# A change to a kernel

A Trainium2 kernel in raw Bass. Each change is traced through the code before it is run; then its result is given, and at the end why.

## The inputs

The reference program's inputs, by name, type and shape:

~~~text
x: float32 [4, 512, 512]
fside_BxSx1_0: float32 [4, 512, 1]
cond_2048: float32 [4, 512]
L1_cond_ada_w: float32 [512, 3072]
L1_cond_ada_b: float32 [3072]
L1_cond_qkv_w: float32 [512, 6144]
L1_cond_qkv_b: float32 [6144]
L1_cond_out_w: float32 [2048, 512]
L1_cond_out_b: float32 [512]
L1_cond_ffn_w1: float32 [512, 2048]
L1_cond_ffn_b1: float32 [2048]
L1_cond_ffn_w2: float32 [2048, 512]
L1_cond_ffn_b2: float32 [512]
~~~

## The kernel

This version passes the check below. Parts that the changes do not touch are left out, as marked.

~~~python
from contextlib import ExitStack
import numpy as np
import concourse.bass as bass
from concourse import mybir
F32 = mybir.dt.float32
F32R = mybir.dt.float32r
I32 = mybir.dt.int32
U16 = mybir.dt.uint16
BF16 = mybir.dt.bfloat16
F16 = mybir.dt.float16
ALU = mybir.AluOpType
ACT = mybir.ActivationFunctionType
AX = mybir.AxisListType
P = 128
B, T, D = 4, 512, 512
H, DH = 16, 128
F = 2048
KTOP = 5120
EPS = 1e-6
SCALE = DH ** -0.5
C = D // P
NT = T // P
KC = F // P
HALF = 1024
QUAD = 4
NHALF = 48
# ... lines 27 to 31 left out
EXACT = "counts up to 2048 are exact in float16"
FIRST_TOTAL = 5
HEAD_STEPS = H - FIRST_TOTAL
# ... lines 35 to 40 stand in the diff
TOP_BIT = float(1 << (LEVEL - 1))
BIG = float(1 << (LEVEL + 1))
FIRST_V, FIRST_S = 992, 1056
# ... lines 44 to 47 left out
for _name, _n in (("bq", H), ("bk", H), ("bv", H), ("ob", C), ("b1", KC), ("b2", C),
# ... lines 49 to 60 left out
BACK_LAST = 7
# ... lines 62 to 79 left out
def v_half(q, j):
    return j if q == 0 else 4 + 6 * (q - 1) + j
def qk_half(h):
    if h < 2:
        return 2 + h
    if h < 14:
        return 4 + 6 * ((h - 2) // 4) + 2 + (h - 2) % 4
    return 24 + h - 14
def unit_half(unit, j):
    return 22 + j if unit == 0 else NQKV + 2 * unit + j
def rows_half(n):
    at = n - unit_half(8, 0)
    return (at // 2, at % 2) if at >= 0 else None
PLACE = places()
PLACES = [(region, half) for region in range(2) for half in range(2)]
def turns():
    turn, uses = {}, dict.fromkeys(PLACES, 0)
    for n in range(NHALF):
        turn[n] = uses[PLACE[n]]
# ... lines 99 to 101 left out
PRE = tuple([v_half(1, 0), v_half(1, 1)] + [unit_half(u, j) for u in (6, 7, 8, 9) for j in range(2)])
EARLY = 4
ORDER = [n for n in range(EARLY)] + list(PRE) + [n for n in range(EARLY, NHALF) if n not in PRE]
AT = {n: k for k, n in enumerate(ORDER)}
AHEAD = EARLY + len(PRE)
DESKS = 3
# ... lines 108 to 110 left out
def mlp_place(n):
    return ("mlp_in", n // 4, n % 4) if n < KC else ("mlp_out", 0, n - KC)
def is_t0(t):
    return isinstance(t, int) and t == 0
def count_split(t):
# ... lines 116 to 121 stand in the diff
    ctx = ExitStack()
    with ctx:
        here = [(nc.sbuf_base + 31) // 32 * 32]
        def at(name, shape, dt, offset):
            return nc.alloc_sbuf_tensor_at(name, shape, dt, offset=offset)
# ... lines 127 to 145 left out
        act_at = room(2 * KC * T * 4)
# ... lines 147 to 149 left out
        prob = at("prob", [P, NT, T], F32, prob_at)
        xr = at("xr", [P, NT, D], F32, prob_at)
        pt_at = room(2 * NT * T * 4)
        probT = at("probT", [P, 2, NT, T], F32R, pt_at)
        low = at("low", [P, NT * T], F32, pt_at)
        eqm = at("eqm", [P, NT * T], BF16, pt_at + NT * T * 4)
        signs = at("signs", [P, NT * T], BF16, pt_at + NT * T * 6)
        v_at = room(2 * 2 * NT * T * 4)
        v = at("v", [P, 2, 2, NT, QUAD * DH], F32R, v_at)
        yT = at("yT", [P, C, T], F32, v_at)
        gate_row = at("gate_row", [P, 2, D], F32, v_at)
# ... lines 161 to 166 stand in the diff
        passed_at = room(2 * FIRST_S)
        passed_s = at("passed_s", [P, FIRST_S], BF16, passed_at)
        gate_t = at("gate_t", [B * 2 * C, P], F32, passed_at)
        small = new("small", [P, NCOLS], F32)
        ident = new("ident", [P, P], F32)
        ones = new("ones", [P, P], F16)
        minus_half = new("minus_half", [P, P], F16)
        before = new("before", [P, P], F16)
# ... lines 175 to 178 left out
        rowmax = new("rowmax", [P, NT], F32)
        nbias = new("nbias", [P, NT], F32)
        nxmax = new("nxmax", [P, NT], F32)
        nxsum = new("nxsum", [P, NT], F32)
        rowsum = new("rowsum", [P, NT], F32)
        rinv = new("rinv", [P, NT], F32)
# ... lines 185 to 197 left out
        cnt_s = new("cnt_s", [P, 1], F16)
        sign_sum = new("sign_sum", [P, 1], F16)
        far_cand = new("far_cand", [P, 1], F32)
        n_eq = new("n_eq", [P, 1], F16)
        need = new("need", [P, 1], F32)
        table = new("table", [P, 1], F32)
        eps = bounds[:, 3:4]
        factor = new("factor", [P, NT], F32)
# ... lines 206 to 211 stand in the diff
        bank = [ctx.enter_context(nc.psum_tensor(f"bank{i}", [P, 512], F32)) for i in range(8)]
        def total(step):
            return bank[6 if step < HEAD_STEPS else 3]
        def sem(name):
            return ctx.enter_context(nc.semaphore(name))
        small_in, ada_in, xn_in, tb_in = sem("small_in"), sem("ada_in"), sem("xn_in"), sem("tb_in")
        xr_in = sem("xr_in")
        raw_in = [sem("raw_in0"), sem("raw_in1")]
        ident_zero, consts_ready = sem("ident_zero"), sem("consts_ready")
        w_hi, w_ready = sem("w_hi"), sem("w_ready")
        w_saved = {place: sem(f"w_saved{place[0]}{place[1]}") for place in PLACES}
        w_in = {place: sem(f"w_in{place[0]}{place[1]}") for place in PLACES}
        ada_done = sem("ada_done")
# ... lines 225 to 233 stand in the diff
        xt_lo0, xm_first = sem("xt_lo0"), sem("xm_first")
        f_done, g_done, h_hi, h_lo = sem("f_done"), sem("g_done"), sem("h_hi"), sem("h_lo")
        gates_turned, gates_copied = sem("gates_turned"), sem("gates_copied")
        y2_half, y2_tile, gated_ready, rows_saved, row_in = (sem("y2_half"), sem("y2_tile"), sem("gated_ready"),
                                                             sem("rows_saved"), sem("row_in"))
        xmax_ready, xexp_done, adj_ready, diag_done = (sem("xmax_ready"), sem("xexp_done"),
                                                       sem("adj_ready"), sem("diag_done"))
        cand_ready, counted_v, counted_s, total_ready = (sem("cand_ready"), sem("counted_v"),
                                                         sem("counted_s"), sem("total_ready"))
        ties_counted, ranks_ready, xm_ready = sem("ties_counted"), sem("ranks_ready"), sem("xm_ready")
        low_scaled = sem("low_scaled")
        signs_summed, far_ready = sem("signs_summed"), sem("far_ready")
        ada_raw, ada_ready = sem("ada_raw"), sem("ada_ready")
        x0_in = [sem(f"x0_in{i}") for i in range(NT)]
        y_added, y2_added = sem("y_added"), sem("y2_added")
        out_stored = sem("out_stored")
        waits_met = sem("waits_met")
# ... lines 251 to 256 left out
        def wait_apart(eng, signal, value):
            eng.wait_ge(signal, value)
            eng.sem_inc(waits_met, 1)
        desk_saved = [sem(f"desk_saved{i}") for i in range(DESKS)]
        def desk(k):
            turn = (k - EARLY) % DESKS
            if turn == 2:
                return qk[:, :, :, :].rearrange("p a s t -> p (a s t)").rearrange("p (s n) -> p s n", s=2)
            at = turn * 2 * HALF
# ... lines 266 to 280 left out
        def _(sp):
# ... lines 282 to 288 left out
            def load_raw(lo, hi, saves=True):
                for k in range(lo, hi):
                    if k >= 2:
                        sp.wait_ge(w_ready, k - 1)
                    by = rows_half(ORDER[k])
                    if by is None:
                        sp.dma_start(wraw[:, k % 2, :], weights[ORDER[k]]).then_inc(raw_in[k % 2], 16)
                    else:
                        at = (by[0] % 2 * 4 + 2 * by[1]) * P
                        sp.dma_start(wraw[:, k % 2, :].rearrange("p (u n) -> p u n", u=C),
                                     by_rows[by[0] // 2][:, :, at:at + 2 * P]).then_inc(raw_in[k % 2], 16)
                    if k >= EARLY + 2 and saves:
                        save_split(k - 2)
            def load_ahead(n, freed, count):
                wait_apart(sp, freed, count)
                sp.wait_ge(w_saved[PLACE[n]], 16 * before_in_place(n, ORDER[:EARLY] + ORDER[AHEAD:]))
                sp.dma_start(w_place(n), scratch[n]).then_inc(w_in[PLACE[n]], 16)
            def load_split(b, n, freed, count):
                wait_apart(sp, freed, count)
                sp.dma_start(w_place(n), scratch[n]).then_inc(w_in[PLACE[n]], 16)
# ... lines 309 to 314 left out
            def load_qk(b, h):
                if h >= 2:
                    load_split(b, qk_half(h), k_done, b * H + (h - 1))
                else:
                    load_split(b, qk_half(h), y2_tile, b * OUT_TILES)
            def load_unit_half(b, u, half):
                n = unit_half(u, half)
                if u == 0:
                    load_split(b, n, v_done, b * H + H)
# ... lines 324 to 330 stand in the diff
                    load_split(b, n, f_done, b * KC + 4 * (u - 5))
                else:
                    load_split(b, n, y2_half, b * OUT_HALVES + (2 * (u - 10) + half + 1))
# ... lines 334 to 336 left out
            def load_x(b):
                sp.dma_start(rank, seq(x_seq, b)).then_inc(xn_in, 16)
                row = cond[b:b + 1, :] if isinstance(b, int) else cond[bass.ds(b, 1), :]
                sp.dma_start(tb[:, :], row.to_broadcast([P, T])).then_inc(tb_in, 16)
            def load_x_again(b):
                sp.dma_start(xr[:, :, :].rearrange("p i d -> p (i d)"), seq(x_seq, b)).then_inc(xr_in, 16)
            def store(b):
                wait_apart(sp, y2_added, (b + 1) * OUT_TILES)
                sp.dma_start(seq(out_seq, b), x2[:, :, :].rearrange("p i d -> p (i d)"))\
                    .then_inc(out_stored, 16)
            def store_tile(t):
                wait_apart(sp, y2_added, (B - 1) * OUT_TILES + t + 1)
                sp.dma_start(out[B - 1].rearrange("(p i) d -> p i d", p=P)[:, t, :], x2[:, t, :])\
                    .then_inc(out_stored, 16)
            def save_gate_rows():
                wait_apart(sp, gates_copied, 1)
                sp.dma_start(gate_rows, gate_t[:, :]).then_inc(rows_saved, 16)
            def load_gate_row(b):
                wait_apart(sp, y_added, b + 1)
# ... lines 356 to 361 stand in the diff
                    save_split(k)
                wait_apart(sp, xm_ready, 1)
                load_x(1)
                save_gate_rows()
                for i in range(DESKS):
                    sp.wait_ge(desk_saved[i], 16 * len(range(i, len(PRE), DESKS)))
# ... lines 368 to 377 stand in the diff
                            save_split(AT[unit_half(5, half)])
                    elif u == 8:
                        load_raw(AT[unit_half(10, 0)], AT[unit_half(10, 0)] + 2, saves=False)
                    for half in range(2):
                        load_ahead(unit_half(u, half), f_done, 4 * (u - 5))
                sp.wait_ge(rows_saved, 16)
                load_gate_row(0)
                load_raw(AT[unit_half(10, 0)] + 2, NHALF)
                save_split(NHALF - 2)
                save_split(NHALF - 1)
                for place in PLACES:
                    sp.wait_ge(w_saved[place], 16 * w_credit(place))
            def sequence(b, last=False):
                load_v(b, 0)
                load_qk(b, 0)
                load_qk(b, 1)
                store(b - 1)
                if not last:
# ... lines 396 to 411 stand in the diff
                load_unit_half(b, 3, 1)
                for u in range(4, 9):
                    load_unit(b, u)
# ... lines 415 to 417 left out
            sp.sem_inc(out_stored, STORE_CREDIT)
            for place in PLACES:
                sp.sem_inc(w_in[place], 16 * w_credit(place))
            for i in range(NT):
                sp.dma_start(rank[:, i * T:(i + 1) * T], x_seq[0][:, i * T:(i + 1) * T]).then_inc(x0_in[i], 16)
            sp.wait_ge(x0_in[NT - 1], 16)
            load_raw(0, 2)
            for c in range(C):
                sp.dma_start(adaw[:, c, :], ada_w[c * P:(c + 1) * P, :]).then_inc(ada_in, 16)
# ... lines 427 to 435 left out
        def _(pool):
# ... lines 437 to 451 left out
            def clear_diagonal(t, *tiles):
                for i in tiles:
                    wait_apart(pool, adj_ready, t * NT + i + 1)
                    nc.gpsimd.affine_select(out=adj[:, i, :], in_=adj[:, i, :], compare_op=ALU.not_equal,
                                            fill=minus_inf, base=-i, pattern=[[1, T]],
                                            channel_multiplier=-NT).then_inc(diag_done, 1)
            def split_lo(k):
                region, half = PLACE[ORDER[k]]
                span = slice(half * HALF, (half + 1) * HALF)
                pool.wait_ge(w_hi, k + 1)
                nc.gpsimd.tensor_tensor(w[:, region, 1, span], wraw[:, k % 2, :],
                                        w[:, region, 0, span].bitcast(F32), ALU.subtract)\
                    .then_inc(w_ready, 1)
# ... lines 465 to 478 left out
            def split_on_desk(k):
                if k == HOLD:
                    wait_apart(pool, cand_ready, LEVEL + 1)
                turn = (k - EARLY) // DESKS
# ... lines 483 to 487 left out
                nc.gpsimd.tensor_tensor(desk(k)[:, 1, :], wraw[:, k % 2, :], desk(k)[:, 0, :].bitcast(F32),
                                        ALU.subtract).then_inc(w_ready, 1)
            def finish_modulation():
# ... lines 491 to 495 left out
                pool.drain()
# ... lines 497 to 499 left out
                pool.drain()
                nc.gpsimd.tensor_copy(ada1[:, :], ada[:, 0:2 * C, 0]).then_inc(ada_ready, 1)
                b2 = small[:, COLS["b2"][0]:COLS["b2"][1]]
                gate2 = ada[:, 5 * C:6 * C, :].rearrange("p c b -> p b c")
                nc.gpsimd.tensor_copy(gates[:, :, 0, :], gate2).then_inc(gated_ready, 1)
# ... lines 505 to 518 stand in the diff
            for k in range(EARLY):
                split_early(k)
            for k in range(EARLY, AHEAD):
                split_on_desk(k)
# ... lines 523 to 530 stand in the diff
            def topk_exp(t):
                for i in range(NT):
                    act_e.wait_ge(xmax_ready, t * NT + (i + 1))
                    nc.scalar.activation(adj[:, i, :], adj[:, i, :], ACT.Exp, bias=nxmax[:, i:i + 1],
                                         accum_out=nxsum[:, i:i + 1]).then_inc(xexp_done, 1)
            def topk_count(t, step):
                at = count_split(t)
                src = keys16[:, at:, 1] if step < LEVEL else low[:, at:]
                if t == 1 and step == 0:
                    act_e.wait_ge(rows_saved, 16)
                act_e.wait_ge(cand_ready, t * (STEPS + 1) + (step + 1))
# ... lines 542 to 544 left out
            def topk_sides(t):
                act_e.wait_ge(cand_ready, t * (STEPS + 1) + STEPS + 1)
# ... lines 547 to 549 left out
                nc.scalar.mul(far_cand[:, :], cand[:, :], -FAR / unit(t, LEVEL)).then_inc(far_ready, 1)
# ... lines 551 to 567 left out
            def split_hi(b, n, freed, count):
                if not is_first(b) or AT[n] < AHEAD:
                    return
                region, half = PLACE[n]
                act_e.wait_ge(freed, count)
                k = AT[n]
                if TURN[n]:
                    act_e.wait_ge(w_saved[PLACE[n]], 16 * before_in_place(n, ORDER[:EARLY] + ORDER[AHEAD:]))
                act_e.wait_ge(raw_in[k % 2], 16 * (k // 2 + 1))
                nc.scalar.copy(w[:, region, 0, half * HALF:(half + 1) * HALF], wraw[:, k % 2, :])\
                    .then_inc(w_hi, 1)
            def split_v(b, q, *halves_of_it):
                for j in halves_of_it or (0, 1):
                    if q:
                        split_hi(b, v_half(q, j), v_done, b * H + QUAD * q)
                    else:
                        split_hi(b, v_half(q, j), y2_half, b * OUT_HALVES - 1 + j)
            def split_qk(b, h):
                if h >= 2:
                    split_hi(b, qk_half(h), k_done, b * H + (h - 1))
                else:
                    split_hi(b, qk_half(h), y2_tile, b * OUT_TILES)
            def split_unit(b, u, *halves_of_it):
                for half in halves_of_it or (0, 1):
                    n = unit_half(u, half)
                    if u == 0:
# ... lines 594 to 599 stand in the diff
                        split_hi(b, n, f_done, b * KC + 4 * (u - 5))
                    else:
                        split_hi(b, n, y2_half, b * OUT_HALVES + (2 * (u - 10) + half + 1))
            def v_part(b, idx):
                act_e.wait_ge(v_done, b * H + (idx + 1))
                if b and idx == 0:
# ... lines 606 to 613 stand in the diff
                                     bias=col("bq", h))\
                    .then_inc(q_hi, 1)
                act_e.wait_ge(k_done, b * H + (h + 1))
                nc.scalar.activation(qk[:, 1, 0, :], bank[5 if h else 2][:, :], ACT.Identity,
# ... lines 618 to 638 stand in the diff
                    v_part(b, h + QUAD)
# ... lines 640 to 649 stand in the diff
                elif h == 11:
                    split_unit(b, 0, half)
            def sequence(b, last=False):
                split_qk(b, 0)
                split_qk(b, 1)
                for idx in range(3):
# ... lines 656 to 662 stand in the diff
                def next_count(place):
                    step = SLOTS.get(place)
                    if not last and step is not None:
                        if step + 1 < STEPS:
                            topk_count(b + 1, step + 1)
                        else:
                            topk_sides(b + 1)
# ... lines 670 to 675 stand in the diff
                        split_unit(b, 3, r // 2)
                    next_count(("out", 2, r))
                split_unit(b, 4)
# ... lines 679 to 683 left out
                for n in range(KC + GELU_LAG):
# ... lines 685 to 688 left out
                    act_e.wait_ge(f_done, b * KC + (f + 1))
                    if f >= 4:
                        act_e.wait_ge(h_lo, b * KC + (f - 3))
                    bk = bank[BANKS["mlp_in"][f]]
# ... lines 693 to 744 left out
        def _(dve):
            V = nc.vector
# ... lines 747 to 849 left out
            def take_moments(lo, hi, parts):
                dve.drain()
                for i in range(lo, hi):
                    ins = V.bn_aggr(meanvar[:, i, :], stats[:, i, 0:parts, :].rearrange("p a s -> p (a s)"))
# ... lines 854 to 857 left out
                dve.drain()
            def scale_rows(k, src, lo, hi):
                dve.wait_ge(std_ready, k + 1)
                V.reciprocal(rstd[:, lo:hi], std[:, lo:hi])
                dve.drain()
                V.tensor_tensor(newt[:, lo:hi], rstd[:, lo:hi], rstd[:, lo:hi], ALU.mult)
                dve.drain()
                V.scalar_tensor_tensor(newt[:, lo:hi], newt[:, lo:hi], -0.5, var[:, lo:hi], ALU.mult, ALU.mult)
                dve.drain()
                V.scalar_tensor_tensor(rstd[:, lo:hi], newt[:, lo:hi], 1.5, rstd[:, lo:hi], ALU.add, ALU.mult)
                dve.drain()
                for i in range(lo, hi):
                    V.tensor_scalar(z[:, i, :], src[:, i, :], meanvar[:, i, 0:1], rstd[:, i:i + 1],
                                    ALU.subtract, ALU.mult).then_inc(z_ready, 1)
            def modulate_lo(k, rows=slice(0, T), done=xt_lo):
                for c in range(C):
                    dve.wait_ge(xt_full, k * C + (c + 1))
                    dve.wait_ge(xt_hi, k * C + (c + 1))
                    V.tensor_tensor(xT[:, 1, c, rows], tmp[:, c, rows], xT[:, 0, c, rows].bitcast(F32),
                                    ALU.subtract).then_inc(done, 1)
# ... lines 878 to 885 stand in the diff
                dve.wait_ge(q_hi, b * H + (h + 1))
                biased_lo(qk[:, 0, 1, :], bank[4 if h else 1][:, :], col("bq", h), qk[:, 0, 0, :]).then_inc(q_lo, 1)
                dve.wait_ge(k_hi, b * H + (h + 1))
                biased_lo(qk[:, 1, 1, :], bank[5 if h else 2][:, :], col("bk", h), qk[:, 1, 0, :]).then_inc(k_lo, 1)
            def topk_under_head(t, h):
# ... lines 891 to 897 left out
                elif h == 3:
                    topk_keys(t, 1, 3)
                elif h == 4:
                    topk_keys(t, 3, NT)
                    start_level(t, 0)
# ... lines 903 to 935 stand in the diff
                V.tensor_scalar(yT[:, u, rows], bk[:, rows], col(bias, u), gates[:, u:u + 1],
                                ALU.add, ALU.mult).then_inc(gated, 1)
            def hidden_lo(b, f):
                dve.wait_ge(h_hi, b * KC + (f + 1))
                V.tensor_tensor(act[:, 1, f, :], tmp[:, f % 4, :], act[:, 0, f, :].bitcast(F32),
                                ALU.subtract).then_inc(h_lo, 1)
            def sequence(b, last=False):
# ... lines 943 to 951 left out
                def step_at(place):
                    if not last and place in SLOTS:
                        topk_step(b + 1, SLOTS[place])
# ... lines 955 to 958 left out
                def mlp_finish(t):
                    bk = bank[BANKS["mlp_out"][t]]
                    dve.wait_ge(y2_tile, b * OUT_TILES + (t + 1))
                    V.tensor_tensor(bk[:, :], bk[:, :], gate_row[:, 0, :], ALU.mult)
                    dve.drain()
                    V.tensor_tensor(x2[:, t, :], x2[:, t, :], bk[:, :], ALU.add).then_inc(y2_added, 1)
                def add_gated_bias():
# ... lines 966 to 968 left out
                    dve.drain()
                def add_back(u, base, bk, lo=0, hi=NT):
                    part = slice(u * P, (u + 1) * P)
                    return V.tensor_tensor(x2[:, lo:hi, part], base[:, lo:hi, part],
                                           bank[bk][:, 0:(hi - lo) * P].rearrange("p (i j) -> p i j", i=hi - lo),
                                           ALU.add)
                def attn_add(u, half=0):
                    dve.wait_ge(y_back, b * Y_PIECES + (u + 1 + half))
                    if u < C - 1:
# ... lines 978 to 985 stand in the diff
                    if r in (1, 2):
                        attn_add(r - 1)
# ... lines 988 to 991 left out
                dve.drain()
# ... lines 993 to 996 left out
                dve.drain()
# ... lines 998 to 1004 left out
                dve.drain()
# ... lines 1006 to 1051 left out
        def _(pe):
# ... lines 1053 to 1074 left out
            def transpose_z(k, tiles=range(NT), chunks=range(C)):
                for i in tiles:
                    pe.wait_ge(z_ready, k * NT + (i + 1))
                    for c in chunks:
                        ins = pe.transpose(bank[c][:, i * P:(i + 1) * P], z[:, i, c * P:(c + 1) * P], ident[:, :])
                        if i == tiles[-1]:
                            ins.then_inc(zt_done, 1)
            def v_mm(bk, m, c):
                part, rows = slice(c * T, (c + 1) * T), slice(m * P, (m + 1) * P)
                return mm3(bk[:, :], xT[:, 0, c, rows], xT[:, 1, c, rows], w[:, 0, 0, part], w[:, 0, 1, part],
                           c == 0, c == C - 1)
            def first_v_tiles(b):
                for c in range(C):
# ... lines 1088 to 1096 left out
                    for m in range(NT - 1):
                        ins = pe.matmul(bank[4 + m][:, :], xT[:, 1, c, m * P:(m + 1) * P], w[:, 0, 0, part],
# ... lines 1099 to 1101 left out
            def v_tiles_by_rows():
# ... lines 1103 to 1113 left out
                for c in range(C):
                    part = slice(c * T, (c + 1) * T)
                    pe.wait_ge(xt_lo, c + 1)
                    for m in range(NT // 2):
                        ins = pe.matmul(bank[4 + m][:, :], xT[:, 1, c, m * P:(m + 1) * P], w[:, 0, 0, part],
# ... lines 1119 to 1121 left out
                for c in range(C):
                    pe.wait_ge(xt_hi, C + c + 1)
                    pe.wait_ge(xt_lo, C + c + 1)
                    ins = v_mm(bank[6], NT // 2, c)
                ins.then_inc(v_done, 1)
            def v_tile(b, idx):
                q, m = idx // 4, idx % 4
                if idx >= QUAD:
                    pe.wait_ge(v_lo, b * H + idx)
                for c in range(C):
                    if m == 0 and c % 2 == 0:
                        w_wait(pe, b, v_half(q, c // 2))
                    ins = v_mm(bank[7], m, c)
                ins.then_inc(v_done, 1)
            def qk_proj(b, h):
                w_wait(pe, b, qk_half(h))
                for which, done in ((0, q_done), (1, k_done)):
                    bk = bank[(4 if h else 1) + which]
                    if h == 1:
                        pe.wait_ge(v_lo, b * H + (which + 1))
                    for c in range(C):
                        part = slice((h % 2) * HALF + c * 2 * P + which * P, (h % 2) * HALF + c * 2 * P + which * P + P)
                        ins = mm3(bk[:, :], w[:, 1, 0, part], w[:, 1, 1, part], xT[:, 0, c, :], xT[:, 1, c, :],
                                  c == 0, c == C - 1)
                    ins.then_inc(done, 1)
# ... lines 1147 to 1184 stand in the diff
                ins.then_inc(pv_done, 1)
            def transpose_back(b, u, gated, back, tiles=range(NT), half=0):
                pe.wait_ge(gated, b * Y_PIECES + (u + 1 + half))
                for i in tiles:
                    bk, at = (BACK_LAST, i - NT // 2) if half else (u, i)
                    ins = pe.transpose(bank[bk][:, at * P:(at + 1) * P], yT[:, u, i * P:(i + 1) * P], ident[:, :])
                ins.then_inc(back, 1)
            def wide(b, phase, u, lo, hi, done, rows=slice(0, T), half=0):
# ... lines 1193 to 1199 stand in the diff
                              act[:, 0, kc, rows], act[:, 1, kc, rows], kc == 0, kc == KC - 1)
                    if kc == KC - 1:
                        ins.then_inc(done, 1)
            def mlp_out(b, last):
                def out_mm(t, kc):
                    region, half = PLACE[unit_half(8 + kc // 4, kc % 4 // 2)]
                    rows = slice(t * P, (t + 1) * P)
                    parts = w[:, region, :, half * HALF:(half + 1) * HALF].rearrange("p a (u k n) -> p a u k n", u=C, k=2)
                    return mm3(bank[BANKS["mlp_out"][t]][:, :], act[:, 0, kc, rows], act[:, 1, kc, rows],
                               parts[:, 0, :, kc % 2, :], parts[:, 1, :, kc % 2, :], kc == 0, kc == KC - 1)
                for kc in range(0, KC - 4, 2):
                    w_wait(pe, b, unit_half(8 + kc // 4, kc % 4 // 2))
                    pe.wait_ge(h_lo, b * KC + (kc + 2))
                    for t in range(OUT_TILES):
                        if kc == 0:
                            pe.wait_ge(h_hi, b * KC + mlp_in_users(BANKS["mlp_out"][t]))
                        out_mm(t, kc)
                        ins = out_mm(t, kc + 1)
                        if t == OUT_TILES - 1:
                            ins.then_inc(y2_half, 1)
# ... lines 1220 to 1224 left out
                for t in range(OUT_TILES):
                    for kc in range(KC - 4, KC):
                        ins = out_mm(t, kc)
                    ins.then_inc(y2_tile, 1)
                    between(b, ("mlp_out", 3, t), last)
            def between(b, place, last):
                if last:
                    return
                if place in SLOTS:
                    take_total(b + 1, SLOTS[place])
                if place == RANK_SLOT:
                    take_ranks(b + 1)
                if place == LN1_SLOT:
                    transpose_z(b * 2 + 2)
            def mlp_in(b, last):
# ... lines 1240 to 1252 left out
                for half in range(2):
                    for c in range(C):
# ... lines 1255 to 1271 left out
                        for f in range(4):
                            ins = mm_lo(f, c, ROWS[half])
# ... lines 1274 to 1276 left out
                for f in range(4, KC):
                    if mlp_in_users(BANKS["mlp_in"][f], f):
                        pe.wait_ge(h_hi, b * KC + mlp_in_users(BANKS["mlp_in"][f], f))
                    for c in range(C):
                        if f % 4 == 0 and c % 2 == 0:
                            w_wait(pe, b, unit_half(4 + f // 4, c // 2))
                        ins = mm(f, c)
                    ins.then_inc(f_done, 1)
                    between(b, ("mlp_in", f // 4, f % 4), last)
            def sequence(b, first=False, last=False):
# ... lines 1287 to 1291 left out
                qk_proj(b, 0)
                if not first:
                    pe.wait_ge(y2_added, b * OUT_TILES)
# ... lines 1295 to 1307 stand in the diff
                wide(b, "out", 3, 0, KC, y_done, ROWS[0])
                transpose_back(b, 2, y_gated, y_back)
                wide(b, "out", 3, 0, 2, y_done, ROWS[1], 1)
                transpose_back(b, 3, y_gated, y_back, range(0, NT // 2))
                wide(b, "out", 3, 2, KC, y_done, ROWS[1], 1)
# ... lines 1313 to 1318 left out
            for step in range(STEPS):
# ... lines 1320 to 1323 left out
                if step >= ADA_STEP:
                    m = step - ADA_STEP
                    for c in range(C):
                        ins = pe.matmul(bank[0][:, m * B:(m + 1) * B], adaw[:, c, m * P:(m + 1) * P],
# ... lines 1328 to 1342 left out
def _half_units(qkv_w, out_w, w1, w2):
# ... lines 1344 to 1347 left out
    halves = np.empty((NHALF, P, HALF), qkv_w.dtype)
    for h in range(H):
        one = np.concatenate([q[:, :, h * DH:(h + 1) * DH], q[:, :, n + h * DH:n + (h + 1) * DH]], axis=2)
        halves[qk_half(h)] = pack(one)
    for g in range(H // QUAD):
        one = pack(q[:, :, 2 * n + g * QUAD * DH:2 * n + (g + 1) * QUAD * DH])
        halves[v_half(g, 0)], halves[v_half(g, 1)] = one[:, :HALF], one[:, HALF:]
# ... lines 1355 to 1385 left out
~~~

## The check

Each version is built for the chip and then run in the instruction-level simulator with its race detector on. The run must end, and the outputs must be finite and agree with the reference within bounds. A version can fail by a data race, a semaphore race, a deadlock, NaN or inf, wrong values, a read of memory that it has not written, or a refusal by the build. The simulator fills memory that was never written with NaN and refuses most reads of bytes that still belong to an earlier tile.

## Change 1, to the kernel above

~~~diff
--- before.py
+++ after.py
@@ -35,6 +35,9 @@
 ROWS = (slice(0, T // 2), slice(T // 2, T))
 Y_PIECES = C + 1
 LNS = 3
+PAIRS = NT // 2
+TURNED_IN_V = 13
+P_UP, V_DOWN = float(2.0 ** 15), float(2.0 ** -15)
 BANKS = {"out": (7, 4, 5, 6, 7), "mlp_out": (4, 5, 6, 7), "mlp_in": (4, 5, 6, 7, 0, 1, 2, 4, 5, 0, 1, 6, 7, 2, 0, 1)}
 def mlp_in_users(bank, before=KC):
     return 1 + max((f for f in range(before) if BANKS["mlp_in"][f] == bank), default=-1)
@@ -116,6 +119,15 @@
     return FIRST_V if is_t0(t) else NCOUNT
 def unit(t, step):
     return UNIT if is_t0(t) and step >= LEVEL else 1.0
+def first_splits(h):
+    halves = [qk_half(h + 2)] if h + 2 < H else [unit_half(1, h + 2 - H)]
+    if h in (3, 7):
+        halves += [v_half(h // QUAD + 2, 0), v_half(h // QUAD + 2, 1)]
+    elif h == 11:
+        halves += [unit_half(0, 0), unit_half(0, 1)]
+    elif h == H - 1:
+        halves += [unit_half(2, 0), unit_half(2, 1)]
+    return halves
 def is_first(b):
     return isinstance(b, int) and b == 0
 def block_kernel(nc, x, cond, weights, ada_w, cols, out):
@@ -161,6 +173,9 @@
         z = at("z", [P, NT, D], F32, v_at + 8192)
         x2 = at("x2", [P, NT, D], F32, v_at + 16384)
         tmp = at("tmp", [P, 4, T], F32, v_at + 24576)
+        homes = ((act_at + (KC - NT) * T * 4, act_at + (2 * KC - NT) * T * 4), (v_at, v_at + 2 * NT * T * 2))
+        halves16 = [at(f"halves16_{n}", [P, NT, 2, T], F16, home[0]) for n, home in enumerate(homes)]
+        turned16 = [at(f"turned16_{n}", [P, NT, 2 * NT, P], F16, home[1]) for n, home in enumerate(homes)]
         tb = new("tb", [P, T], F32)
         flip = tb[:, :].bitcast(I32)
         passed_v = tb[:, :].bitcast(BF16)
@@ -206,6 +221,10 @@
         gates = new("gates", [P, B, 2, C], F32)
         def col(name, i):
             return small[:, COLS[name][0] + i:COLS[name][0] + i + 1]
+        def halves_of(h):
+            return halves16[h >= TURNED_IN_V]
+        def turned_of(h):
+            return turned16[h >= TURNED_IN_V]
         scratch = nc.dram_tensor("split_weights", (NHALF, P, 2, HALF), F32, kind="Internal").ap()
         gate_rows = nc.dram_tensor("gate_rows", (B * 2 * C, P), F32, kind="Internal").ap()
         by_rows = weights[unit_half(8, 0):unit_half(8, 0) + 8].rearrange("(u j) p n -> j p u n", j=2)
@@ -225,9 +244,9 @@
         q_done, k_done, v_done, pv_done = sem("q_done"), sem("k_done"), sem("v_done"), sem("pv_done")
         q_hi, k_hi, v_hi, o_hi = sem("q_hi"), sem("k_hi"), sem("v_hi"), sem("o_hi")
         q_lo, k_lo, v_lo, o_lo = sem("q_lo"), sem("k_lo"), sem("v_lo"), sem("o_lo")
-        scores, nbias_ready, exp_done, prob_ready = (sem("scores"), sem("nbias_ready"),
-                                                     sem("exp_done"), sem("prob_ready"))
-        pt_done, pt_hi, pt_lo = sem("pt_done"), sem("pt_hi"), sem("pt_lo")
+        scores, nbias_ready, exp_done = sem("scores"), sem("nbias_ready"), sem("exp_done")
+        rinv_ready, p16_hi, p16_lo = sem("rinv_ready"), sem("p16_hi"), sem("p16_lo")
+        turned_in, widened = [sem("turned_in0"), sem("turned_in1")], sem("widened")
         y_done, y_gated, y_back = sem("y_done"), sem("y_gated"), sem("y_back")
         var_ready, std_ready, z_ready = sem("var_ready"), sem("std_ready"), sem("z_ready")
         zt_done, xt_full, xt_hi, xt_lo = sem("zt_done"), sem("xt_full"), sem("xt_hi"), sem("xt_lo")
@@ -324,7 +343,7 @@
                 elif u == 1:
                     load_split(b, n, k_done, b * H + (H - 1 + half))
                 elif u in (2, 3) and half == 0:
-                    load_split(b, n, pv_done, b * H + (H - 1 + u - 2))
+                    load_split(b, n, pv_done, b * H + (H - 2 if u == 2 else H))
                 elif u < 6:
                     load_split(b, n, y_done, b * Y_PIECES + (u - 1 if u < 5 else Y_PIECES))
                 elif u < 10:
@@ -356,6 +375,16 @@
                 rows = gate_rows.rearrange("(b k) p -> b (k p)", b=B)
                 sp.dma_start(gate_row[:, :, :].rearrange("p k d -> p (k d)"), rows[b:b + 1].to_broadcast([P, 2 * D]))\
                     .then_inc(row_in, 16)
+            def turn(b, h):
+                k = b * H + h
+                for pair in range(PAIRS):
+                    if k:
+                        wait_apart(sp, widened, (k - 1) * PAIRS + pair + 1)
+                    wait_apart(sp, p16_lo, k * NT + 2 * (pair + 1))
+                    sp.dma_start_transpose(
+                        turned_of(h)[:, 2 * pair:2 * pair + 2, :, :].rearrange("p i n t -> p (i n) t"),
+                        halves_of(h)[:, 2 * pair:2 * pair + 2, :, :].rearrange("p i a s -> p (i a s)"))\
+                        .then_inc(turned_in[pair], 16)
             def first_sequence():
                 load_raw(2, AHEAD + 2)
                 for k in range(EARLY):
@@ -368,10 +397,14 @@
                 for n in PRE:
                     if n in (v_half(1, 0), v_half(1, 1)):
                         load_ahead(n, v_done, QUAD)
-                load_raw(AHEAD + 2, AT[unit_half(3, 0)])
-                wait_apart(sp, pt_done, H * NT)
-                load_x_again(1)
-                load_raw(AT[unit_half(3, 0)], AT[unit_half(10, 0)])
+                at = AHEAD
+                for h in range(H):
+                    turn(0, h)
+                    if h == H - 1:
+                        load_x_again(1)
+                    load_raw(at + 2, at + 2 + len(first_splits(h)))
+                    at += len(first_splits(h))
+                load_raw(at + 2, AT[unit_half(10, 0)])
                 for u in (6, 7, 8, 9):
                     if u == 7:
                         for half in range(2):
@@ -396,16 +429,20 @@
                     wait_apart(sp, xm_ready, b + 1)
                     load_x(b + 1)
                 for h in range(2, H):
+                    if h >= 3:
+                        turn(b, h - 3)
                     if h % QUAD == 2 and h < 14:
                         load_v(b, h // QUAD + 1)
                     if h == 14:
                         load_unit(b, 0)
                     load_qk(b, h)
+                turn(b, H - 3)
                 load_unit_half(b, 1, 0)
+                turn(b, H - 2)
                 load_unit_half(b, 1, 1)
                 load_unit_half(b, 2, 0)
+                turn(b, H - 1)
                 if not last:
-                    wait_apart(sp, pt_done, b * (H * NT) + H * NT)
                     load_x_again(b + 1)
                 load_unit_half(b, 3, 0)
                 load_unit_half(b, 2, 1)
@@ -505,14 +542,30 @@
                 nc.gpsimd.tensor_tensor(gates[:, :, 1, :], gate2, b2.unsqueeze(1).to_broadcast([P, B, C]), ALU.mult)\
                     .then_inc(gated_ready, 1)
             def first_sequence():
-                for k in range(AHEAD, NHALF):
-                    if ORDER[k] == qk_half(4):
-                        clear_diagonal(1, 0, 1)
-                    if ORDER[k] == qk_half(5):
-                        clear_diagonal(1, 2, 3)
+                at = AHEAD
+                for h in range(H):
+                    n = len(first_splits(h))
+                    for k in range(at, at + max(1, n - 1)):
+                        split_lo(k)
+                    widen(0, h)
+                    for k in range(at + max(1, n - 1), at + n):
+                        split_lo(k)
+                    at += n
+                    if h < 2:
+                        clear_diagonal(1, 2 * h, 2 * h + 1)
+                for k in range(at, NHALF):
                     if ORDER[k] == unit_half(5, 0):
                         first_rows_lo(0)
                     split_lo(k)
+            def widen(b, h):
+                k = b * H + h
+                for pair in range(PAIRS):
+                    wait_apart(pool, turned_in[pair], 16 * (k + 1))
+                    pool.wait_ge(pv_done, b * H + h)
+                    rows = slice(2 * pair * P, 2 * (pair + 1) * P)
+                    nc.gpsimd.tensor_copy(
+                        probT[:, :, :, rows].rearrange("p a j (i t) -> p i (a j) t", i=2),
+                        turned_of(h)[:, 2 * pair:2 * pair + 2, :, :]).then_inc(widened, 1)
             clear_diagonal(0, *range(NT))
             pool.wait_ge(cand_ready, 1)
             scale_low()
@@ -523,8 +576,10 @@
             finish_modulation()
             first_sequence()
             for b in range(1, B):
-                if b < B - 1:
-                    clear_diagonal(b + 1, *range(NT))
+                for h in range(H):
+                    widen(b, h)
+                    if b < B - 1 and h < 2:
+                        clear_diagonal(b + 1, 2 * h, 2 * h + 1)
                 first_rows_lo(b)
         @block.scalar
         def _(act_e):
@@ -594,6 +649,8 @@
                         split_hi(b, n, v_done, b * H + H)
                     elif u == 1:
                         split_hi(b, n, k_done, b * H + H)
+                    elif u in (2, 3) and half == 0:
+                        split_hi(b, n, pv_done, b * H + (H - 2 if u == 2 else H))
                     elif u < 6:
                         split_hi(b, n, y_done, b * Y_PIECES + (u - 1 if u < 5 else Y_PIECES))
                     elif u < 10:
@@ -606,8 +663,10 @@
                     act_e.wait_ge(y2_added, b * OUT_TILES)
                 if idx == QUAD:
                     act_e.wait_ge(out_stored, b * 16 + STORE_CREDIT)
+                if b and idx in (2 * QUAD, 3 * QUAD):
+                    act_e.wait_ge(pv_done, b * H + idx - QUAD)
                 bk = bank[4 + idx] if idx < 4 else bank[7]
-                nc.scalar.copy(v[:, (idx // 4) % 2, 0, idx % 4, :], bk[:, :]).then_inc(v_hi, 1)
+                nc.scalar.mul(v[:, (idx // 4) % 2, 0, idx % 4, :], bk[:, :], V_DOWN).then_inc(v_hi, 1)
             def qk_part(b, h):
                 act_e.wait_ge(q_done, b * H + (h + 1))
                 nc.scalar.activation(qk[:, 0, 0, :], bank[4 if h else 1][:, :], ACT.Identity,
@@ -618,21 +677,23 @@
                                      bias=col("bk", h))\
                     .then_inc(k_hi, 1)
             def head(b, h, last):
+                k = b * H + h
                 for i in range(NT):
-                    if h == 0 and i == 1:
-                        split_v(b, 1, 1)
                     act_e.wait_ge(nbias_ready, b * (H * NT) + (h * NT + i + 1))
                     nc.scalar.activation(prob[:, i, :], bank[i][:, :], ACT.Exp, bias=nbias[:, i:i + 1],
                                          scale=SCALE, accum_out=rowsum[:, i:i + 1]).then_inc(exp_done, 1)
+                if k:
+                    for pair in range(PAIRS):
+                        act_e.wait_ge(turned_in[pair], 16 * k)
+                for i in range(NT):
+                    act_e.wait_ge(rinv_ready, k * PAIRS + i // 2 + 1)
+                    nc.scalar.mul(halves_of(h)[:, i, 0, :], prob[:, i, :], rinv[:, i:i + 1]).then_inc(p16_hi, 1)
                 if h + 1 < H:
                     qk_part(b, h + 1)
                 if h + 2 < H:
                     split_qk(b, h + 2)
                 else:
                     split_unit(b, 1, h - (H - 2))
-                for j in range(NT):
-                    act_e.wait_ge(pt_done, b * (H * NT) + (h * NT + j + 1))
-                    nc.scalar.copy(probT[:, 0, j, :], bank[j][:, :]).then_inc(pt_hi, 1)
                 if FIRST_TOTAL <= h + 1 and not last:
                     topk_count(b + 1, h + 1 - FIRST_TOTAL)
                 if h + QUAD < H:
@@ -640,10 +701,13 @@
                 if h == 0 and not last:
                     topk_exp(b + 1)
                 refill(b, h, 0)
+                if h:
+                    o_part(b, h - 1)
+                refill(b, h, 1)
+            def o_part(b, h):
                 act_e.wait_ge(pv_done, b * H + (h + 1))
                 nc.scalar.activation(act[:, 0, h, :], bank[6][:, :], ACT.Identity, bias=col("bv", h))\
                     .then_inc(o_hi, 1)
-                refill(b, h, 1)
             def refill(b, h, half):
                 if h in (3, 7):
                     split_v(b, h // QUAD + 2, half)
@@ -656,7 +720,6 @@
                     v_part(b, idx)
                 qk_part(b, 0)
                 nc.scalar.activation(table[:, :], ident[:, 0:1], ACT.Exp)
-                split_v(b, 1, 0)
                 v_part(b, 3)
                 for h in range(H):
                     head(b, h, last)
@@ -670,6 +733,7 @@
                 split_unit(b, 2, 0)
                 next_count(("out", 1, 2))
                 next_count(("out", 1, 3))
+                o_part(b, H - 1)
                 split_unit(b, 2, 1)
                 for r in range(4):
                     if r % 2 == 0:
@@ -878,8 +942,9 @@
             def v_part(b, idx):
                 dve.wait_ge(v_hi, b * H + (idx + 1))
                 bk = bank[4 + idx] if idx < 4 else bank[7]
-                V.tensor_tensor(v[:, (idx // 4) % 2, 1, idx % 4, :], bk[:, :],
-                                v[:, (idx // 4) % 2, 0, idx % 4, :].bitcast(F32), ALU.subtract).then_inc(v_lo, 1)
+                V.scalar_tensor_tensor(v[:, (idx // 4) % 2, 1, idx % 4, :], bk[:, :], V_DOWN,
+                                       v[:, (idx // 4) % 2, 0, idx % 4, :].bitcast(F32), ALU.mult, ALU.subtract)\
+                    .then_inc(v_lo, 1)
             def biased_lo(dst, src, bias, hi):
                 return V.scalar_tensor_tensor(dst, src, bias, hi.bitcast(F32), ALU.add, ALU.subtract)
             def qk_part(b, h):
@@ -903,33 +968,36 @@
                 elif h >= FIRST_TOTAL:
                     count(t, h + 1 - FIRST_TOTAL)
             def head(b, h, last):
-                tile = h * NT
-                for i in range(NT + 1):
-                    if i < NT:
-                        dve.wait_ge(scores, b * (H * NT) + (tile + i + 1))
-                        V.reduce_max(rowmax[:, i:i + 1], bank[i][:, :], AX.X)
-                    if i:
-                        dve.wait_ge(exp_done, b * (H * NT) + (tile + i))
-                        V.reciprocal(rinv[:, i - 1:i], rowsum[:, i - 1:i])
+                k = b * H + h
+                for i in range(NT):
+                    dve.wait_ge(scores, b * (H * NT) + (h * NT + i + 1))
+                    V.reduce_max(rowmax[:, i:i + 1], bank[i][:, :], AX.X)
                     dve.drain()
-                    if i < NT:
-                        V.tensor_scalar(nbias[:, i:i + 1], rowmax[:, i:i + 1], -SCALE, None, ALU.mult)\
-                            .then_inc(nbias_ready, 1)
-                    if i:
-                        V.tensor_scalar(prob[:, i - 1, :], prob[:, i - 1, :], rinv[:, i - 1:i], None, ALU.mult)\
-                            .then_inc(prob_ready, 1)
+                    V.tensor_scalar(nbias[:, i:i + 1], rowmax[:, i:i + 1], -SCALE, None, ALU.mult)\
+                        .then_inc(nbias_ready, 1)
                 if FIRST_TOTAL <= h and not last:
                     topk_move(b + 1, h - FIRST_TOTAL)
+                for pair in range(PAIRS):
+                    two = slice(2 * pair, 2 * pair + 2)
+                    dve.wait_ge(exp_done, b * (H * NT) + h * NT + 2 * pair + 2)
+                    V.tensor_scalar(rowsum[:, two], rowsum[:, two], 1.0 / P_UP, None, ALU.mult)
+                    dve.drain()
+                    V.reciprocal(rinv[:, two], rowsum[:, two]).then_inc(rinv_ready, 1)
+                dve.drain()
+                for i in range(NT):
+                    dve.wait_ge(p16_hi, k * NT + i + 1)
+                    V.scalar_tensor_tensor(halves_of(h)[:, i, 1, :], prob[:, i, :], rinv[:, i:i + 1],
+                                           halves_of(h)[:, i, 0, :], ALU.mult, ALU.subtract).then_inc(p16_lo, 1)
                 if h + 1 < H:
                     qk_part(b, h + 1)
-                for j in range(NT):
-                    dve.wait_ge(pt_hi, b * (H * NT) + (tile + j + 1))
-                    V.tensor_tensor(probT[:, 1, j, :], bank[j][:, :], probT[:, 0, j, :].bitcast(F32),
-                                    ALU.subtract).then_inc(pt_lo, 1)
+                dve.drain()
                 if not last:
                     topk_under_head(b + 1, h)
                 if h + QUAD < H:
                     v_part(b, h + QUAD)
+                if h:
+                    o_part(b, h - 1)
+            def o_part(b, h):
                 dve.wait_ge(o_hi, b * H + (h + 1))
                 biased_lo(act[:, 1, h, :], bank[6][:, :], col("bv", h), act[:, 0, h, :]).then_inc(o_lo, 1)
             def gate(gated, u, bias, gates, bk, rows=slice(0, T)):
@@ -978,8 +1046,9 @@
                         return add_back(u, xm, u)
                     return add_back(u, xm, BACK_LAST if half else u, half * NT // 2, (half + 1) * NT // 2)
                 step_at(("out", 1, 2))
+                step_at(("out", 1, 3))
+                o_part(b, H - 1)
                 attn_gate(0)
-                step_at(("out", 1, 3))
                 attn_gate(1)
                 for r in range(4):
                     step_at(("out", 2, r))
@@ -1147,38 +1216,37 @@
             def head(b, h, last):
                 pe.wait_ge(q_lo, b * H + (h + 1))
                 pe.wait_ge(k_lo, b * H + (h + 1))
+                if h:
+                    pe.wait_ge(exp_done, b * (H * NT) + h * NT)
                 for i in range(NT):
                     rows = slice(i * P, (i + 1) * P)
                     mm3(bank[i][:, :], qk[:, 0, 0, rows], qk[:, 0, 1, rows], qk[:, 1, 0, :], qk[:, 1, 1, :],
                         True, True).then_inc(scores, 1)
                 step = h - FIRST_TOTAL
                 if 0 <= step < HEAD_STEPS and not last:
-                    pe.wait_ge(o_lo, b * H + (h + 1))
+                    pe.wait_ge(o_lo, b * H + h)
                     take_total(b + 1, step)
                 if h + 1 < H:
                     qk_proj(b, h + 1)
-                if h == H - 1:
-                    wide(b, "out", 0, 9, KC - 1, y_done)
-                    wide(b, "out", 1, 0, 6, y_done)
-                pe.wait_ge(prob_ready, b * (H * NT) + (h * NT + NT))
-                for j in range(NT):
-                    for i in range(NT):
-                        ins = pe.transpose(bank[j][:, i * P:(i + 1) * P], prob[:, i, j * P:(j + 1) * P], ident[:, :])
-                    ins.then_inc(pt_done, 1)
                 if h + QUAD < H:
                     v_tile(b, h + QUAD)
                 elif h < H - 1:
+                    if h == H - QUAD:
+                        pe.wait_ge(v_lo, b * H + H)
                     wide(b, "out", 0, 3 * (h + QUAD - H), 3 * (h + QUAD - H) + 3, y_done)
                 else:
-                    wide(b, "out", 1, 6, 8, y_done)
+                    wide(b, "out", 0, 9, KC - 2, y_done)
+                if h:
+                    attend(b, h - 1, step if not last else -1)
+            def attend(b, h, step):
                 q, m = h // QUAD, h % QUAD
                 if m == 0:
                     pe.wait_ge(v_lo, b * H + 4 * (q + 1))
                 pe.wait_ge(o_lo, b * H + (h + 1))
-                if 0 <= step < HEAD_STEPS and not last:
+                if 0 <= step < HEAD_STEPS:
                     pe.wait_ge(cand_ready, (b + 1) * (STEPS + 1) + (step + 2))
+                pe.wait_ge(widened, (b * H + h + 1) * PAIRS)
                 for j in range(NT):
-                    pe.wait_ge(pt_lo, b * (H * NT) + (h * NT + j + 1))
                     part = slice(m * P, (m + 1) * P)
                     ins = mm3(bank[6][:, :], v[:, q % 2, 0, j, part], v[:, q % 2, 1, j, part],
                               probT[:, 0, j, :], probT[:, 1, j, :], j == 0, j == NT - 1)
@@ -1193,7 +1261,7 @@
                 for kc in range(lo, hi):
                     if kc % 8 == 0:
                         w_wait(pe, b, unit_half(u, kc // 8))
-                    if kc >= KC - 2:
+                    if kc >= KC - 3:
                         pe.wait_ge(o_lo, b * H + (kc + 2))
                     part = slice(kc * P, (kc + 1) * P)
                     ins = mm3(bank[BANKS[phase][u + half]][:, rows], w[:, u % 2, 0, part], w[:, u % 2, 1, part],
@@ -1295,13 +1363,20 @@
                 v_tile(b, 3)
                 for h in range(H):
                     head(b, h, last)
-                wide(b, "out", 1, 8, 10, y_done)
+                wide(b, "out", 1, 0, 6, y_done)
+                pe.wait_ge(exp_done, b * (H * NT) + H * NT)
+                between(b, ("out", 1, 2), last)
+                wide(b, "out", 1, 6, 12, y_done)
+                between(b, ("out", 1, 3), last)
+                wide(b, "out", 1, 12, KC - 1, y_done)
+                wide(b, "out", 0, KC - 2, KC - 1, y_done)
+                attend(b, H - 1, -1)
+                wide(b, "out", 2, 0, 3, y_done)
                 wide(b, "out", 0, KC - 1, KC, y_done)
-                between(b, ("out", 1, 2), last)
-                wide(b, "out", 1, 10, KC, y_done)
-                between(b, ("out", 1, 3), last)
+                wide(b, "out", 1, KC - 1, KC, y_done)
+                parts = (3, 6, 10, 13, KC)
                 for r in range(4):
-                    wide(b, "out", 2, 4 * r, 4 * r + 4, y_done)
+                    wide(b, "out", 2, parts[r], parts[r + 1], y_done)
                     if r < 2:
                         transpose_back(b, r, y_gated, y_back)
                     between(b, ("out", 2, r), last)
~~~

### Trace

1. The diff in order.
- Constants PAIRS=2, TURNED_IN_V=13, and P_UP/V_DOWN = 2^15/2^-15. New `first_splits`.
- `halves16`/`turned16`, F16, overlaid on `act` and `v`. Semaphores `rinv_ready`, `p16_hi`, `p16_lo`, `turned_in`, `widened` replace `prob_ready` and `pt_*`.
- SP: unit 2/3 waits, `turn`, raw loads interleaved with turns.
- Pool: `widen`, splits per head, and `clear_diagonal` two tiles at a time.
- ScalarE: V_DOWN, a new `pv_done` wait in `v_part`, halves in `head`, `o_part` one head late, `split_v(b, 1, ..)` gone.
- VectorE: scaled `v` low part, paired reciprocals, low halves, late `o_part`.
- PE: transposes gone, `attend(h-1)` at the end of `head(h)`, output projection reordered, KC-3 threshold.

2. Overlays. Each F16 tile is 4·2·512·2 = 8192 bytes. Home 0 starts at `act_at` + 12·2048, which is `act[:,0,12..15]`, and its turned tile is `act[:,1,12..15]`. Does `o_part(12)` overwrite live halves? It waits for `pv_done` 13, hence `attend(12)`, which waited for `widened` 26. Both the DMA read and the Pool read are over. Home 1 is `v[:,0,0]` and `v[:,0,1]`, used from head 13. ScalarE ran `o_part(11)` in head 12 and so saw `pv_done` 12, the last reader of slot 0 quarter 2. Closed.

3. Transpose indices. `turned[p,i,(a j),t]` = `halves[t,i,a,j·128+p]`, and `widen` puts it at `probT[p,a,j,i·128+t]`, the same place as the old transposes. (a j) merges, since 4·512 = 2048. The data is 2-byte, the destination is SBUF, and there are 128 partitions on SP. All transposes come from the SP stream, so the Trainium skill's corruption between transposing streams in its DMA page does not arise. Each pair has its own semaphore.

4. Scaling. `rowsum`·2^-15 then reciprocal gives 2^15/sum. Halves reach at most 32768, below float16's limit. `v` high and low are both scaled by 2^-15, so the product is right and `bv` is added unscaled. Values hold.

5. `prob`, `rinv` and the halves. Next head's Exp waits for `nbias_ready`, issued by VectorE after its low-half reads and drains. `rinv` is rewritten only after all four `p16_hi`. Halves are rewritten after `turned_in` reaches 16·k. `load_x_again` follows `turn(.,15)`, whose waits cover all four `p16_lo`. Closed.

6. First-sequence counts. AHEAD = 14. Heads 0..2 split indices 14..16; head 3 splits 17, 18, 19 (`qk_half(5)`, `v_half(2,0)`, `v_half(2,1)`); head 11 splits 29..31; head 15 splits 35..37. `at` ends at 38 = AT[unit 3, half 0], matching Pool's final range. For head 3, Pool splits 17 and 18, widens head 3, then splits 19. ScalarE makes the high part of 19 after `o_part(2)`, `pv_done` 3. Of Pool's widenings, `attend(2)` needs only `widen(2)`. No cycle.

7. Bank 6 and `o_lo`. `kc=15` waits for 17, so the count carries one credit. `take_total` in head h waits for b·H+h, meaning `o_part(h-2)` is done; the last bank 6 user is `attend(h-2)`. `attend(h-1)` then waits for `cand_ready` step+2, which `topk_move` supplies. Bank 3 at step 11 follows the `exp_done` wait for all 16 heads. Kc 13 in head 15 waits for 15. Unit 0 in bank 7 waits for `v_lo` 16. Closed.

8. The two slots of `v`. The old head waited for `pv_done` h+1 before ending, so head 3's attention was complete before head 4's `v_part(8)`. That order now moves. In PE `head(0,4)`: scores, `qk_proj(5)`, `v_tile(0,8)`, then `attend(0,3)`. In ScalarE `head(0,4)`: Exp, halves, `qk_part(5)`, `split_qk(6)`, `topk_count(1,0)`, `v_part(0,8)`, and only later `o_part(3)` with `pv_done` 4. `v_part(8)` writes `v[:,0,0,0,:]`, since (8//4)%2 = 0. `attend(3)` reads `v[:,0,0,j,384:512]`, with j=0 in that row.

9. Which wait orders them? The new one is `if b and idx in (2 * QUAD, 3 * QUAD): act_e.wait_ge(pv_done, b * H + idx - QUAD)`. For b=1 it waits for 16+4 and closes the hazard. For b=0 it is skipped. The only direct wait left is `v_done` 9, raised by `v_tile(8)`, which PE issues before `attend(3)`.

10. Could another chain close b=0? `turned_in` 64 needs `turn(0,3)`: `widened` of head 2 and `p16_lo` of head 3. `split_qk(6)` needs `k_done` 5, raw index 20 (after `w_ready` 19) and an older save. `v_tile(8)` needs `w_ready` for index 19, issued behind `widen(0,3)`, whose wait is `pv_done` ≥ 3, covering attends 0..2 only. `topk_count(1,0)` waits for `rows_saved` and `cand_ready`; on VectorE `start_level` in head 4 comes before `o_part(3)`. The waiters printed for the fourth `pv_done` are `widen(0,4)` and `o_part(3)`; neither precedes `v_part(8)`. The bodies of the top-k helpers are left out, but none needs attention output by any printed line.

11. VectorE's low part `v[:,0,1,0,:]` waits for `v_hi` 9 alone, so it has the same gap. Head 8 repeats it: `v_part(0,12)` writes slot 1 row 0 while `attend(0,7)` may still read it.

12. Are the readers perhaps always finished? `attend(3)` starts after `v_tile(8)` and still runs four groups of three matmuls, while ScalarE may begin upon `v_done` 9. The accesses are unordered, and likely overlap. SP cycles: `turn(b,h-3)` before `load_qk(b,h)` needs only head h-3's halves and `widen(h-4)`, all earlier than the load's consumer in head h-1. No deadlock precedes the race.

13. Forecast: the rest holds where its lines are printed; the unguarded reuse of `v` in the first sequence, at heads 4 and 8, should be reported as a data race. Wrong values would only be its consequence.

Verdict before the run: it fails with a data race (chance of passing: 10 in 100).

### Result

The version failed with a data race.

~~~text
RaceCondition: Single-core race (core 0)
WRITE(v_63) without proper synchronization with prior op READ(v_63) which is PE instruction #602, but this WRITE is only synchronized with PE instructions through #600.
Prior Instruction I-10060 :  PE Matmult out=[dt.float32@bank6_set:[[512, 128], [1, 512]]] in=[dt.float32r@probT_59_set+2048:[[4096, 128], [1, 512]], dt.float32r@v_63_set+384:[[8192, 128], [1, 128]]] start_tensor_calc=False stop_tensor_calc=False tile_size=(128, 128) tile_position=(0, 0) 
Current Instruction I-2557 : ACT Activation wait:S[v_done]>=9 out=[dt.float32r@v_63_set:[[8192, 128], [1, 512]]] in=[dt.float32@bank7_set:[[512, 128], [1, 512]], 0, 0.000030517578125, 0] func=ActivationFunctionType.Identity  update:S[v_hi]++1
~~~

## Trying a fix

Steps 8 to 10 found this: the message's ACT write at `v_done>=9` is `v_part(0, 8)`, and its PE read at `v_63_set+384` belongs to `attend(0, 3)`. The guard's `b and` drops the needed `pv_done` wait; removing it also covers head 8 of step 11.

~~~diff
--- before.py
+++ after.py
@@ -664,5 +664,5 @@
                 if idx == QUAD:
                     act_e.wait_ge(out_stored, b * 16 + STORE_CREDIT)
-                if b and idx in (2 * QUAD, 3 * QUAD):
+                if idx in (2 * QUAD, 3 * QUAD):
                     act_e.wait_ge(pv_done, b * H + idx - QUAD)
                 bk = bank[4 + idx] if idx < 4 else bank[7]
~~~

With b=0 the waits become `pv_done` 4 and 8, so all four attends on the slot end before rows 0 to 3 are rewritten; VectorE follows through `v_hi`. The new risk is a cycle, but `attend(3)` and `attend(7)` need only `widened` 8 and 16, earlier `o_lo` counts and, for head 8, `cand_ready` from a `topk_move` ahead of `v_part`. A later fault in left-out lines could still show. Chance of passing: 77 in 100.

The patched version passed the check.

The pass, in the simulator and not on a chip, confirms that the one-line wait cures the race without a deadlock. It orders slightly more than the write of row 0 needs: an attend reads row 0 only at j=0, and its `pv_done` comes after its reads of rows 1 to 3 as well. By the printed lines, placing ScalarE's `v_part` behind `o_part` would also order the write; this was not run. That `topk_move` raises `cand_ready` rests on a left-out body.

## Why change 1 failed

A write into a reused `v` slot has to wait for the last read of its old contents; the rule follows from the code. Before the change, `act_e.wait_ge(pv_done, b * H + (h + 1))` inside `head` stood ahead of the next head's `v_part`.

The Trainium skill's architecture page calls unsynchronised concurrent access to one memory a real hazard, so a chip would be exposed too. The damage was not measured.

The trace in hindsight. The forecast was right. Steps 8 and 9 decided it: the reordered PE `head(0,4)` and the wait skipped at b=0.

Recounted and right: split indices 17 to 19 for head 3 and the final `at` of 38, `turned_in` 64, and `pv_done` ≥ 3 in `widen(0,3)`.

Step 7's credit on `o_lo` is inferred from the 17 that kc=15 waits for; its increment is not printed. Step 10 rested on left-out top-k helpers and on the unprinted `w_wait`; the message settles that no chain through them ordered this write.

Step 11's VectorE gap and the head 8 case were not reported separately. The patched version has neither: `pv_done` 4 and 8 precede `v_hi` 9 and 13.

To carry over. When a consumer is delayed by one loop trip, list each buffer whose reuse its old completion wait protected, and check that a wait, or a chain of waits, still orders every reuse, those in the first sequence included. Here the guard `if b and` left out b=0 although slots are already reused at idx 8 and 12.
